# A change to a kernel

A Trainium2 kernel in raw Bass. Each change is traced through the code before it is run; then its result is given, and at the end why.

## The inputs

From the reference program:

~~~python
kernel_name = 'mk_gnn_resnorm_d2_gnn_r8_237d4e'
~~~

The reference program's inputs, by name, type and shape:

~~~text
x: float32 [6250, 128]
src: int32 [100000]
dst: int32 [100000]
edge_attr_3: float32 [100000, 3]
edge_weight: float32 [100000]
L0_gnn_W_lin: float32 [128, 128]
L0_gnn_Wf1: float32 [50, 128]
L0_gnn_bf1: float32 [128]
L0_gnn_Wf2: float32 [128, 128]
L0_gnn_bf2: float32 [128]
L0_gnn_Wm1: float32 [128, 128]
L0_gnn_bm1: float32 [128]
L0_gnn_Wm2: float32 [128, 128]
L0_gnn_bm2: float32 [128]
L1_gnn_W_up0: float32 [32, 32]
L1_gnn_W_up1: float32 [32, 32]
L1_gnn_mlp_w0: float32 [8, 64]
L1_gnn_mlp_b0: float32 [64]
L1_gnn_mlp_w1: float32 [64, 64]
L1_gnn_mlp_b1: float32 [64]
L1_gnn_mlp_w2: float32 [64, 128]
L1_gnn_mlp_b2: float32 [128]
L1_gnn_W_out0: float32 [64, 32]
L1_gnn_W_out1: float32 [64, 32]
~~~

## The kernel

This version passes the check below. Parts that the changes do not touch are left out, as marked.

~~~python
from contextlib import ExitStack
import itertools
import math
import numpy as np
import concourse.bass as bass
from concourse import mybir
F32 = mybir.dt.float32
BF16 = mybir.dt.bfloat16
I32 = mybir.dt.int32
I16 = mybir.dt.int16
ALU = mybir.AluOpType
ACT = mybir.ActivationFunctionType
# ... lines 13 to 16 left out
SLOTS = 4
# ... lines 18 to 33 left out
def padded_edges(edges):
    return -(-edges // (SLOTS * HALF)) * SLOTS * HALF
# ... lines 36 to 46 left out
class Half:
    def __init__(self, rel, count, counter=None):
        self.rel, self.count, self.counter = rel, count, counter or Counter()
        self.slot, self.pair_slot, self.parity = rel % SLOTS, rel // 2 % 2, rel % 2
# ... lines 51 to 54 left out
    def number(self, scale=1, plus=0):
        return self.counter.value(SLOTS * scale, self.rel * scale + plus)
    def upto(self, back=0):
        return self.counter.value(SLOTS, self.rel + 1 - back)
    def pair_upto(self, back=0):
        return self.counter.value(SLOTS // 2, self.rel // 2 + 1 - back)
    def pair(self):
        return self.counter.value(SLOTS // 2, self.rel // 2)
    def uses(self, scale, back=0):
        return self.counter.value(scale, (self.rel // SLOTS + 1 - back) * scale)
# ... lines 65 to 67 left out
def all_halves(iterations, step, behind):
    count = iterations * SLOTS
    for n in range(count + behind):
        step(Half(n, count))
def for_halves(eng, iterations, step, behind, alone=()):
    count = iterations * SLOTS
    written = sorted(set(range(min(2, iterations))) | set(alone))
    for n, here in enumerate(written):
        for i in range(here * SLOTS, (here + 1) * SLOTS):
            step(Half(i, count))
        end = (written + [iterations])[n + 1]
        if end > here + 1:
            with eng.Fori(here + 1, end) as it:
                counter = Counter(eng, it, here + 1)
                for s in range(SLOTS):
# ... lines 83 to 86 left out
    def __init__(self, rel, tiles, rows, counter=None):
        self.rel, self.tiles, self.rows, self.counter = rel, tiles, rows, counter or Counter()
# ... lines 89 to 121 left out
class Rows:
    def __init__(self, layer, engine, chunk, start, apart, rows, halves):
        self.layer, self.engine, self.chunk = layer, engine, chunk
        self.start, self.apart, self.rows = start, apart, rows
        self.first = start + apart + 2
        self.count = (halves - 2 - self.first) // apart + 1
# ... lines 128 to 131 left out
    def iterations(self):
        return [(self.first + k * self.apart) // SLOTS for k in range(self.count)]
# ... lines 134 to 141 left out
def complete_after(edges, nodes, halves):
    whole = nodes // (UNIT_TILES * P)
    ends = [edges / HALF * math.sqrt((u + 1) * UNIT_TILES * P / nodes) for u in range(whole)]
    return [min(2 * math.ceil((e + 1.5) / 2), halves) for e in ends] + [halves]
def build(nc, x, src, dst, edge_attr, edge_weight, W_lin, Wf1, bf1, Wf2, bf2, Wm1, bm1, Wm2, bm2,
# ... lines 147 to 149 left out
    iterations = edges // (SLOTS * HALF)
    halves = iterations * SLOTS
    chunks = halves * HALF_CHUNKS
    pairs = halves // 2
# ... lines 154 to 157 left out
    complete = complete_after(edges, nodes, halves)
    early = [u for u in units if complete[u.rel] < halves]
# ... lines 160 to 165 left out
    row_halves = [Rows(0, "sp", 3, 16, 22, 12, halves),
                  Rows(0, "act", 2, 16, 32, 8, halves),
                  Rows(1, "sp", 3, 16, 18, 15, halves),
                  Rows(1, "act", 2, 16, 20, 13, halves)]
# ... lines 170 to 178 left out
    near_dram = nc.dram_tensor("near_lengths", (halves, HALF), F32).ap()
# ... lines 180 to 185 left out
    ident = sb("ident", [P, P])
# ... lines 187 to 215 left out
    bases = sb("bases", [1, halves], I32)
# ... lines 217 to 223 left out
    sent = sb("sent", [P, SLOTS, HALF_CHUNKS, P])
# ... lines 225 to 254 left out
    bank = [ctx.enter_context(nc.psum_tensor(f"bank{i}", [P, HALF], F32)) for i in range(8)]
    quads = [b[:, :].rearrange("p (j c) -> p j c", j=4) for b in bank]
    filtA = [bank[i] for i in (0, 1, 6, 7)]
    filtB = quads[2:4]
    filt1 = [quads[i] for i in (1, 2, 3, 6)]
# ... lines 260 to 299 left out
    def edge_sems(layer):
        by_dma = {"r_in": sems(f"L{layer}_r_in", 2), "landed": sems(f"L{layer}_landed", SLOTS)}
        own = (("squared", "basis", "capped", "exped", "logged", "soft"),
               ("act1", "filt2", "act2", "dots", "scaled", "dot", "ways"))[layer]
        return by_dma | {k: sem(f"L{layer}_{k}") for k in
                         ("filt1", "filt", "msg", "window", "added") + own}
# ... lines 306 to 313 left out
    def output_bank(u):
        return quads[0 if u is units[-1] else 7]
# ... lines 316 to 350 left out
    def _(pool):
        g = nc.gpsimd
        g.memset(ident[:], 0.0).then_inc(s_pool, 1)
        pool.wait_ge(s_pool, 1)
        g.affine_select(out=ident[:], in_=ident[:], compare_op=ALU.not_equal, fill=1.0, base=0,
# ... lines 356 to 393 left out
        def gather(sm, table, layer):
            for n in range(halves):
                if n >= SLOTS:
                    pool.wait_ge(sm["msg"], n - SLOTS + 1)
                for j in range(HALF_CHUNKS):
# ... lines 399 to 403 left out
                    pool.indirect_dma_start(sent[:, n % SLOTS, j, :], None, table,
                                            bass.IndirectOffsetOnAxis(pick, 0))\
                        .then_inc(sm["landed"][n % SLOTS], 16)
# ... lines 407 to 412 left out
    def _(sp):
# ... lines 414 to 463 left out
        def load_basis(h):
# ... lines 465 to 467 left out
            wait(sp, L0["filt1"], read)
# ... lines 469 to 499 left out
        for u in units:
# ... lines 501 to 507 left out
            if u.rel == len(units) - 3:
                sp.wait_ge(s_const, 8)
                sp.wait_ge(d_near, 16)
                load_basis(Half(0, halves))
        all_halves(iterations, move_basis, 2)
        def load_embedding(h):
# ... lines 514 to 516 left out
            wait(sp, L1["filt1"], h.pair_upto(2))
# ... lines 518 to 530 left out
        for n in range(SLOTS):
            load_embedding(Half(n, halves))
        store_units(units, s_rows, v_dram, table_rows, s_table)
        for n in range(SLOTS, halves):
            load_embedding(Half(n, halves))
# ... lines 536 to 540 left out
    def _(act):
# ... lines 542 to 552 left out
        def copy_product(sm, u):
# ... lines 554 to 556 left out
            a.activation(rows_out[slot][0:u.rows, 0:u.tiles, :],
                         quads[2 + u.slot][0:u.rows, 0:u.tiles, :], ACT.Copy)\
# ... lines 559 to 609 left out
        def place_rows(layer, sm, n):
            for r in rows_of_layer(layer):
# ... lines 612 to 615 left out
                wait(act, sm["msg"], n - SLOTS + 1)
                a.activation(sent[:, n % SLOTS, r.chunk, :], by_rows[r.engine][:, k % 2, :],
# ... lines 618 to 671 left out
        def layer1(h):
            place_rows(1, L1, h.rel - 2)
            if h.parity == 0 and h.real():
                g = h.pair_slot
                wait(act, L1["filt1"], h.pair_upto())
# ... lines 677 to 683 left out
                    wait(act, L1["filt"], b.upto(3))
                    a.activation(h2[:, g, :], bank[0][:], ACT.Silu, bias=b1_c)\
                        .then_inc(L1["act2"], 1)
            u = early_at(h.rel - 8)
            if u is not None:
                wait(act, dense1["moments"], u.upto())
                a.preload_act_table_set("natural_log_exp_and_others")
                root(dense1, u)
                a.preload_act_table_set("silu_and_others")
            own_rows(1, h, v_dram)
        all_halves(iterations, layer1, 1)
        a.preload_act_table_set("natural_log_exp_and_others")
        for u in late:
            root(dense1, u)
        all_roots(dense1_any)
    @block.tensor
    def _(pe):
        t_ = nc.tensor
        pe.wait_ge(s_ident, 1)
        pe.wait_ge(d_wlin, 16)
        t_.transpose(bank[6][:, 0:P], W_lin_sb[:], ident[:]).then_inc(s_wT, 1)
        turns = [0]
        def turn_rows(rows):
            if turns[0] >= 2:
                pe.wait_ge(s_turned, turns[0] - 1)
            for j, r in enumerate(rows):
                last = t_.transpose(quads[6 + turns[0] % 2][:, j, 0:pairs], r,
                                    ident[0:pairs, 0:pairs])
            last.then_inc(s_turn, 1)
            turns[0] += 1
        def turn_all(tile_rows):
            for j in range(0, pair_chunks, 4):
                turn_rows([tile_rows[:, (j + i) * P:(j + i + 1) * P] for i in range(4)])
        pe.wait_ge(s_wTc, 1)
        def turn_unit(sm, u):
            pe.wait_ge(d_x[u.rel // 2], 16 * min(2, len(units) - u.rel // 2 * 2))
            wait(pe, sm["copied"], u.upto(2))
            for t in range(u.tiles):
                last = t_.transpose(bank[u.slot][:, t * P:t * P + u.rows], row_tile(u, t),
                                    ident[0:u.rows, 0:u.rows])
            last.then_inc(sm["turned"], 1)
        def product_unit(sm, u, weight):
            wait(pe, sm["copied"], u.upto())
            wait(pe, sm["ready"], u.upto(2))
            for t in range(u.tiles):
                last = t_.matmul(quads[2 + u.slot][0:u.rows, t, :],
                                 unit_T[:, u.slot, t * P:t * P + u.rows], weight[:],
                                 start=True, stop=True)
            last.then_inc(sm["product"], 1)
        for u in units:
            turn_unit(table0, u)
            if u.rel >= 1:
                product_unit(table0, units[u.rel - 1], W_linT)
            if u.rel == 6:
                pe.wait_ge(s_dve, 1)
                turn_all(src_f)
        product_unit(table0, units[-1], W_linT)
        pe.wait_ge(s_dve, 3)
        turn_all(rel2)
        pe.wait_ge(s_fits, 1)
        pe.wait_ge(s_const, 1)
        pe.wait_ge(s_turned, 4)
        t_.matmul(bank[6][0:1, 0:1], fits_row[:], ones[0:pairs, :], start=True, stop=True)\
            .then_inc(s_flag, 1)
        def turn_ways(part):
            c, first = part // 2, part % 2 * 4
            if part == 0:
                pe.wait_ge(d_rows[3], 16)
            wait(pe, s_ways_copied, part)
            for j in range(first, first + 4):
                last = t_.transpose(quads[3][:, j - first, 0:pairs],
                                    attr[:, j * P * 3 + c:((j + 1) * P - 1) * 3 + c + 1:3],
                                    ident[0:pairs, 0:pairs])
            last.then_inc(s_ways_turned, 1)
        def bias_onto(out_bank, n_tiles, rows, which, start, stop):
            return t_.matmul(out_bank[0:rows, 0:n_tiles, :], ones_bf[0:3, 0:rows],
                             bias3[0:3, which:which + 1, :].broadcast_to([3, n_tiles, P]),
                             start=start, stop=stop, skip_group_check=True)
        def products(out_bank, n_tiles, rows, lhs, weight, start, stop):
            for j in range(n_tiles):
# ... lines 764 to 769 stand in the diff
            b = h.before(2)
            wait(pe, sm["added"], b.upto())
            ps = winps[p][:, :].rearrange("p (k n) -> p k n", n=WINDOW)
            for k in range(outputs):
                for j in range(HALF_CHUNKS):
                    last = t_.matmul(ps[:, k, :], msg[:, p, j, k * P:(k + 1) * P],
                                     onehot[:, p, j, :], start=(j == 0),
                                     stop=(j == HALF_CHUNKS - 1))
            last.then_inc(sm["window"], 1)
        def every_window(sm, ev, h, outputs):
            p = h.parity
            first = h.number(all_windows // 2)
            with pe.Fori(1, all_windows // 2 + 1) as i:
                use = pe.snap(i + first)
                wait(pe, sm["msg"], h.upto())
                for q in range(2):
                    ps = winps[q][:, :].rearrange("p (k n) -> p k n", n=WINDOW)
                    pe.wait_ge(ev["onehot"][q], use)
                    pe.wait_ge(ev["added"][q], use)
                    for k in range(outputs):
                        for j in range(HALF_CHUNKS):
                            last = t_.matmul(ps[:, k, :], msg[:, p, j, k * P:(k + 1) * P],
                                             onehot[:, q, j, :], start=(j == 0),
                                             stop=(j == HALF_CHUNKS - 1))
                    last.then_inc(ev["window"][q], 1)
        def after(h, k):
            return Half(h.rel + k, h.count, h.counter)
        def hidden0(h):
            o = after(h, 1)
            wait(pe, L0["basis"], h.pair_upto())
            b = o.before(SLOTS)
            wait(pe, L0["soft"], b.upto())
            for part in range(2):
                cs = slice(part * HALF // 2, (part + 1) * HALF // 2)
                for q in (h, o):
                    rows = slice(q.parity * SPREAD, q.parity * SPREAD + RADIAL)
                    last = t_.matmul(filtA[q.slot][:, cs], Wf1_sb[rows, :],
                                     basis[rows, q.pair_slot, cs], start=True, stop=True,
                                     skip_group_check=True)
                    if part == 1:
                        last.then_inc(L0["filt1"], 1)
        def filter0(h):
            p = h.parity
            b = h.before(1)
            wait(pe, L0["msg"], b.upto())
            wait(pe, L0["soft"], h.upto())
            products(filtB[0], HALF_CHUNKS, P, lambda j: hid[:, p, j * P:(j + 1) * P],
                     Wf2_sb[:], True, False)
            bias_onto(filtB[0], HALF_CHUNKS, P, 0, False, True).then_inc(L0["filt"], 1)
        def hidden1(h):
            g = h.pair_slot
            wait(pe, L1["r_in"][g], h.uses(16))
            b = h.before(2)
            wait(pe, L1["act2"], b.pair_upto())
            t_.matmul(bank[0][:, :], w0_sb[:], emb_in[:, g, :], start=True, stop=True)\
                .then_inc(L1["filt1"], 1)
        def second1(h):
            g = h.pair_slot
            wait(pe, L1["act1"], h.pair_upto())
            t_.matmul(bank[0][:, :], w1_sb[:], h1[:, g, :], start=True, stop=True)\
                .then_inc(L1["filt2"], 1)
        def filter1(h):
            o = after(h, 1)
            g = h.pair_slot
            b = o.before(SLOTS)
            wait(pe, L1["msg"], b.upto())
            wait(pe, L1["act2"], h.pair_upto())
            for j in range(HALF_CHUNKS):
                for q in (h, o):
                    rows = slice(q.parity * HIDDEN, (q.parity + 1) * HIDDEN)
                    t_.matmul(filt1[q.slot][:, j, :], h2[rows, g, j * P:(j + 1) * P],
                              w2_sb[rows, :], start=(j == 0), stop=False, skip_group_check=True)
            for q in (h, o):
                three = slice(q.parity * HIDDEN, q.parity * HIDDEN + 3)
                t_.matmul(filt1[q.slot], ones_bf[three, :],
                          bias3[three, 2:3, :].broadcast_to([3, HALF_CHUNKS, P]),
                          start=False, stop=True, skip_group_check=True).then_inc(L1["filt"], 1)
        def first_unit(sm, u, out_bank):
            wait(pe, L0["added"], complete[u.rel] if sm is dense0 else halves)
            t_.matmul(out_bank[:, 0:u.cols], Wm1_sb[:], sums[:, 0, unit_cols(u)],
                      start=True, stop=True).then_inc(sm["first"], 1)
        def features(out_quads, u):
            t_.matmul(out_quads[0:u.rows, 0:u.tiles, :], ident[0:u.rows, 0:u.rows],
                      x_sb[0:u.rows, u.rel * UNIT_TILES:u.rel * UNIT_TILES + u.tiles, :],
                      start=True, stop=False, skip_group_check=True)
        def ahead_of_second(u, out_quads):
            features(out_quads, u)
            bias_onto(out_quads, u.tiles, u.rows, 1, False, False)
        def second_unit(sm, u, out_quads):
            wait(pe, sm["hidden"], u.upto())
            products(out_quads, u.tiles, u.rows,
                     lambda t: unit_hid[u.slot][:, t * P:t * P + u.rows], Wm2_sb[:], False, True)\
                .then_inc(sm["second"], 1)
        def turn_new(sm, u, out_bank):
            wait(pe, sm["normed"], u.upto())
            for t in range(u.tiles):
                last = t_.transpose(out_bank[:, t * P:t * P + u.rows], row_tile(u, t),
                                    ident[0:u.rows, 0:u.rows])
            last.then_inc(sm["turned"], 1)
        def turn_tiles(u, out_bank):
            for t in range(u.tiles):
                pe.wait_ge(s_tiles, t + 1)
                last = t_.transpose(out_bank[:, t * P:t * P + u.rows], row_tile(u, t),
                                    ident[0:u.rows, 0:u.rows])
            last.then_inc(dense0["turned"], 1)
        def up_unit(sm, u, out_quads):
            wait(pe, sm["copied"], u.upto())
            pe.wait_ge(d_up, 16 * 21)
            for t in range(u.tiles):
                last = t_.matmul(out_quads[0:u.rows, t, :],
                                 unit_T[:, u.slot, t * P:t * P + u.rows], W_up_sb[:],
                                 start=True, stop=True)
            last.then_inc(sm["product"], 1)
        def layer0(h):
            if ways_at(h) is not None and ways_at(h) < 6:
                turn_ways(ways_at(h))
            if h.parity == 0 and h.real():
# ... lines 887 to 892 stand in the diff
                filter0(b)
            u = early_at(h.rel - 7)
            if u is not None:
                wait(pe, s_rows, u.upto(1))
                first_unit(dense0, u, bank[3])
            u = early_at(h.rel - 9)
            if u is not None:
                wait(pe, dense0["hidden"], u.upto())
                ahead_of_second(u, quads[3])
                second_unit(dense0, u, quads[3])
            u = early_at(h.rel - 11)
            if u is not None and u is not early[-1]:
                turn_new(dense0, u, bank[3])
            u = early_at(h.rel - 12)
            if u is not None and u is not early[-1]:
                up_unit(dense0, u, quads[3])
        def finish0():
            a, b, c = early[-1], late[0], late[1]
            turn_new(dense0, a, bank[3])
            first_unit(dense0, b, bank[0])
            first_unit(dense0, c, bank[1])
            up_unit(dense0, a, quads[3])
            ahead_of_second(b, quads[6])
# ... lines 916 to 923 stand in the diff
            for u in units:
                first_unit(dense0_any, u, bank[0])
                ahead_of_second(u, quads[6])
                second_unit(dense0_any, u, quads[6])
                wait(pe, dense0_any["saved"], u.upto())
            for u in units:
                turn_new(dense0_any, u, bank[0])
                up_unit(dense0_any, u, quads[6])
                wait(pe, s_rows, u.upto())
        def output_unit(sm, u, out_quads):
            if sm is dense1_any:
                pe.wait_ge(L1["added"], halves)
            if sm is dense1_any or u not in late:
                features(out_quads, u)
            wait(pe, L1["added"], complete[u.rel] if sm is dense1 else halves)
            pe.wait_ge(s_weights, 2)
            for t in range(u.tiles):
                first = (u.rel * UNIT_TILES + t) * P
                for k, w in enumerate((W_outA, W_outB)):
                    last = t_.matmul(out_quads[0:u.rows, t, :], sums[:, k, first:first + u.rows],
                                     w[:], start=False, stop=t == u.tiles - 1 and k == 1,
                                     skip_group_check=True)
            last.then_inc(sm["second"], 1)
        def outputs_any():
            for u in units:
                output_unit(dense1_any, u, quads[6])
                wait(pe, dense1_any["saved"], u.upto())
        def layer1(h):
            if h.parity == 0 and h.real():
                hidden1(h)
            b = h.before(1)
            if h.parity == 1 and b.real():
                second1(b)
            b = h.before(3)
            if b.parity == 0 and b.real():
                filter1(b)
            b = h.before(5)
            if b.real():
                if b.rel == halves - 1:
# ... lines 963 to 968 stand in the diff
                wait(pe, s_done, u.upto(1))
                output_unit(dense1, u, output_bank(u))
        def layer0_any(h):
            if ways_at(h) == 0:
                for part in range(6):
                    turn_ways(part)
            if h.parity == 0:
                hidden0(h)
            filter0(h)
            every_window(L0, every[0], h, 1)
        def layer1_any(h):
            if h.parity == 0:
                hidden1(h)
                second1(h)
                filter1(h)
            every_window(L1, every[1], h, 2)
        def tables_read(sm):
            pe.wait_ge(sm["ready"], last_unit + 1)
        tables_read(table0)
        pe.wait_ge(d_weights, 16 * 5)
        pe.wait_ge(d_bparts, 48)
        pe.wait_ge(s_flag, 2)
        flag = pe.value_load(sorted_flag[0:1, 0:1], min_val=0, max_val=1)
        with pe.If(flag):
            all_halves(iterations, layer0, 6)
            finish0()
        with pe.Else():
            pe.wait_ge(s_dve, 2)
            turn_all(dst_f[:, :])
            for_halves(pe, iterations, layer0_any, 0, range(2, 6))
            units_any()
        flag = pe.value_load(sorted_flag[0:1, 0:1], min_val=0, max_val=1)
        with pe.If(flag):
            all_halves(iterations, layer1, 5)
            for u in late:
                output_unit(dense1, u, output_bank(u))
        with pe.Else():
            for_halves(pe, iterations, layer1_any, 0)
            outputs_any()
    @block.vector
    def _(dve):
        v = nc.vector
        steps = [0]
        def then(ins):
            steps[0] += 1
            ins.then_inc(s_own, 1)
            dve.wait_ge(s_own, steps[0])
        turned = [0]
        def copy_turn(tile_T):
            for j in (0, 4):
                turned[0] += 1
                dve.wait_ge(s_turn, turned[0])
                v.tensor_copy(tile_T[:, :, j:j + 4].rearrange("p g j -> p j g"),
                              quads[6 + (turned[0] - 1) % 2][:, :, 0:pairs]).then_inc(s_turned, 1)
        for w_sb in (w0_sb, w1_sb, W_up_sb, W_outA, W_outB):
            last = v.memset(w_sb[:], 0.0)
        last.then_inc(s_blocks, 1)
        dve.wait_ge(d_rows[0], 16)
        v.tensor_copy(src_f, src_i[:]).then_inc(s_dve, 1)
        dve.wait_ge(d_rows[1], 16)
        v.tensor_copy(dst_f[:], dst_i[:]).then_inc(s_dve, 1)
        dve.wait_ge(s_dve, 2)
        d3 = dst_f[:, :].rearrange("g (a b) -> g a b", b=HALF)
        v.tensor_tensor(rel_f, d3, d3[:, :, 0:1].broadcast_to([pairs, 2, HALF]),
                        ALU.subtract).then_inc(s_dve, 1)
        dve.wait_ge(d_rows[2], 16)
        then(v.tensor_scalar(beyond, wt_rows, 1.0, FAR, ALU.is_gt, ALU.mult))
        v.scalar_tensor_tensor(out=wt_rows, in0=wt_rows, scalar=0.0, in1=beyond, op0=ALU.max,
                               op1=ALU.add).then_inc(s_near, 1)
        dve.wait_ge(s_const, 8)
        delta = np.float32(CUTOFF) / np.float32(RADIAL - 1)
        number = neg_centers
        then(v.tensor_scalar(pair_no[:], number[:], 0.0, None, ALU.add))
        then(v.tensor_scalar(pair_no[SPREAD:P, :], number[SPREAD:P, :], float(SPREAD), None,
                             ALU.add))
        then(v.tensor_scalar(is_radial[:], number[:], float(RADIAL), None, ALU.is_lt))
        then(v.tensor_scalar(is_bessel[:], number[:], float(RADIAL), None, ALU.is_ge))
        then(v.tensor_scalar(exp_bias[:], number[:], -float(RADIAL), -1.0 / (BESSEL - 1), ALU.add,
                             ALU.mult))
        then(v.tensor_tensor(exp_bias[:], exp_bias[:], is_bessel[:], ALU.mult))
# ... lines 1049 to 1103 left out
        def cap0(h):
# ... lines 1105 to 1107 left out
            wait(dve, L0["filt1"], h.upto())
# ... lines 1109 to 1118 left out
        def rows_there(layer, sm, h):
            last = h.counter.start * SLOTS + h.rel
            fewer = sum(len(chunks_by_rows(layer, n)) for n in range(h.slot, last + 1, SLOTS))
            wait(dve, sm["landed"][h.slot],
                 h.counter.value(64, (h.rel // SLOTS + 1) * 64 - 16 * fewer))
# ... lines 1124 to 1126 left out
        def msg0(h):
# ... lines 1128 to 1132 left out
            v.tensor_tensor(msg[:, p, :, 0:P], filtB[0], sent[:, h.slot], ALU.mult)\
                .then_inc(L0["msg"], 1)
        def msg1(h):
            p = h.parity
            filt = filt1[h.slot].rearrange("p j (i m) -> p j i m", m=MUL)
# ... lines 1138 to 1167 left out
        def loop_layer(step, lag):
# ... lines 1169 to 1175 left out
            count = iterations * SLOTS
            for first in range(-lag, count, SLOTS):
                values = load_bases(max(first, 0), min(first + SLOTS, count) - max(first, 0))
                for i in range(first, min(first + SLOTS, count)):
                    step(Half(i + lag, count), values[i - max(first, 0)] if i >= 0 else None)
        def copy_way(part):
            c, first = part // 2, part % 2 * 4
            dve.wait_ge(s_ways_turned, part + 1)
            v.tensor_copy(dirT[:, :, first:first + 4, c].rearrange("p g j -> p j g"),
                          quads[3][:, :, 0:pairs]).then_inc(s_ways_copied, 1)
# ... lines 1186 to 1256 left out
        def finish0():
# ... lines 1258 to 1262 left out
            copy_rows(dense0, a, quads[3])
# ... lines 1264 to 1268 left out
            statistics(dense0, b, quads[6])
            statistics(dense0, c, quads[7])
            dve.wait_ge(dense0["inverse"], b.rel + 1)
            for t in range(b.tiles):
                v.tensor_scalar(row_tile(b, t), quads[6][0:b.rows, t, :],
# ... lines 1274 to 1276 left out
            normed_unit(c, quads[7])
            copy_turned(dense0, b, bank[0])
            copy_turned(dense0, c, bank[1])
            copy_rows(dense0, b, quads[6])
            copy_rows(dense0, c, quads[7])
# ... lines 1282 to 1285 left out
        def units_any():
# ... lines 1287 to 1289 left out
            for u in units:
# ... lines 1291 to 1301 left out
                statistics(dense0_any, u, quads[6])
                save_unit(dense0_any, u, quads[6])
            dve.wait_ge(dense0_any["inverse"], 1)
            for u in units:
# ... lines 1306 to 1308 left out
                copy_rows(dense0_any, u, quads[6])
# ... lines 1310 to 1313 left out
        def outputs_any():
            dve.wait_ge(dense1["inverse"], len(units))
            for u in units:
                statistics(dense1_any, u, quads[6])
                save_unit(dense1_any, u, quads[6])
# ... lines 1319 to 1322 left out
        def layer0(h, base):
# ... lines 1324 to 1334 left out
            if b4.real():
                one_hots(b4, L0)
                if h.rel == halves + 3:
# ... lines 1338 to 1349 left out
            if u is not None:
                assert h.rel < halves + 3
# ... lines 1352 to 1354 left out
            if u is not None:
                statistics(dense0, u, quads[3])
            u = early_at(h.rel - 11)
            if u is not None:
                normed_unit(u, quads[3])
# ... lines 1360 to 1363 left out
            if u is not None and u is not early[-1]:
                copy_rows(dense0, u, quads[3])
# ... lines 1366 to 1495 left out
~~~

## The check

Each version is built for the chip and then run in the instruction-level simulator with its race detector on. The run must end, and the outputs must be finite and agree with the reference within bounds. A version can fail by a data race, a semaphore race, a deadlock, NaN or inf, wrong values, a read of memory that it has not written, or a refusal by the build. The simulator fills memory that was never written with NaN and refuses most reads of bytes that still belong to an earlier tile. The race detector takes semaphore waits and drains, with what follows from them, as order. Queue order serves between TensorE's matmuls and transposes, except in the row-tile case below; on another engine it does not order a compute instruction's write after an earlier compute instruction's read, whatever the distance. It also counts as data races, when nothing orders them, two engines on one PSUM bank and 32-partition quadrant, reads included; two matmuls from different row tiles of one tiling mode into one bank and quadrant; and two Pool instructions in which different Q7 cores both read or both write the same 16 partitions, the cores being counted from each operand's start partition. A wait on an engine's compute instruction covers its earlier compute instructions. Most reads of SBUF or PSUM bytes last written under another tensor's name are refused, padding included.

## Change 1, to the kernel above

~~~diff
--- before.py
+++ after.py
@@ -764,6 +764,9 @@
                 last = t_.matmul(out_bank[0:rows, j, :], lhs(j), weight, start=start and j == 0,
                                  stop=stop and j == n_tiles - 1, skip_group_check=True)
             return last
+        def idle_products(out_quads, n):
+            for i in range(n):
+                t_.matmul(out_quads[:, i % 4, :], ident[:], ident[:], start=True, stop=True)
         def window_sums(sm, h, outputs):
             p = h.parity
             wait(pe, sm["msg"], h.upto())
@@ -887,6 +890,8 @@
                 hidden0(h)
             b = h.before(5)
             if b.real():
+                if b.rel == halves - 1:
+                    idle_products(quads[1], 10)
                 window_sums(L0, b, 1)
             b = h.before(3)
             if b.real():
@@ -916,8 +921,10 @@
             second_unit(dense0, b, quads[6])
             ahead_of_second(c, quads[7])
             second_unit(dense0, c, quads[7])
+            idle_products(filtB[0], 6)
             turn_tiles(b, bank[0])
             turn_new(dense0, c, bank[1])
+            idle_products(filtB[0], 2)
             up_unit(dense0, b, quads[6])
             up_unit(dense0, c, quads[7])
         def units_any():
@@ -963,6 +970,7 @@
                     wait(pe, s_done, len(early))
                     for u in late:
                         features(output_bank(u), u)
+                    idle_products(filt1[(halves - 2) % SLOTS], 7)
                 window_sums(L1, b, 2)
             u = early_at(h.rel - 6)
             if u is not None:
~~~

### Trace

1. Hunks in order.
- Hunk 1 defines `idle_products(out_quads, n)`: n matmuls ident × ident into `out_quads[:, i % 4, :]`, start and stop both True, no semaphore.
- Hunk 2, layer0 at b.rel == halves - 1: 10 of them into `quads[1]`, bank 1, before the last `window_sums`.
- Hunk 3, finish0: 6, then 2, into `filtB[0]` = `quads[2]`, bank 2.
- Hunk 4, layer1 at b.rel == halves - 1: 7 into `filt1[(halves - 2) % SLOTS]`.

2. Are the operands legal? `ident` is [P, P] in SBUF, and `features` already uses it as the stationary operand beside `x_sb`. The output is [128, 128], one quarter of a bank, since `quads` splits 512 columns by j=4. For n=10, i % 4 gives 0,1,2,3,0,1,2,3,0,1, so it stays in bounds. PE waited for `s_ident` at its start, so ident is written. The data are zeros and ones, so no NaN arises.

3. Bank 1 in layer0. Here h.rel = halves + 4, inside the `all_halves(iterations, layer0, 6)` range, which ends at halves + 5. The last hidden0 write to `filtA[1]` is for half halves - 3, because halves is a multiple of 4. Could a reader of that half still be running? `filter0` for half halves - 1 was issued at h.rel = halves + 2 and executed `wait(pe, L0["soft"], h.upto())`, that is soft >= halves. `hidden0` reuses a filtA bank on the strength of soft alone (`o.before(SLOTS)`), so soft is the final step over the bank. Half halves - 3 is covered with two halves to spare.

4. Next user of bank 1: `first_unit(dense0, c, bank[1])` in finish0, with start=True, on PE. MATMULs complete in program order, and both use all 128 rows, so no row-tile split arises. Its readers wait for `first`, incremented by that later matmul. The idle group leaves has_written bits set; start=True clears them over the bank before the overwrite. Early units use bank 3 in the printed PE code, so none has a result waiting in bank 1.

5. Bank 2 in finish0. The last filter0 output, half halves - 1, is read by DVE in `msg0` (`filtB[0], sent[...]`, incrementing msg). The last `window_sums` waits `sm["msg"], h.upto()` = halves, and it precedes finish0 in PE order. So that read is over before either idle batch. The surrounding work uses banks 0, 1, 3, 6 and 7: `statistics` on 6 and 7, `copy_turned` on 0, 1 and 3, `copy_rows` on 3, 6 and 7. None shares bank 2. The left-out DVE and ACT lines cannot be inspected, but no printed PE write puts anything for them in bank 2 at this stage. The table product in `quads[2 + u.slot]` is older: `tables_read(table0)` waited for all of ready.

6. Do the idle bits in bank 2 hurt layer1? `filter1` writes slot 1 there with start=(j == 0), clearing the bank. Its first j=0 matmul clears, and j=1..3 find clear bits and overwrite. Its rows 64 to 127 form a smaller tile than the full array. The collision rule concerns different row tiles of one tiling mode, and the full array mode has a single tile. The same bank took a K=128 product followed by a K=3 bias in filter0, so the full array mode and a smaller one meet there already.

7. Bank of hunk 4. (halves - 2) % 4 = 2, so `filt1[2]` = `quads[3]`, bank 3. It held half halves - 2. The idle batch sits before `window_sums(L1, b, 2)`, whose wait is msg >= halves. Is msg1 of half halves - 2 finished by then? The previous trip, h.rel = halves + 3, ran window_sums for half halves - 2 and waited msg >= halves - 1. The count is one per half, as `n - SLOTS + 1` in gather and place_rows shows. So msg1 for halves - 2 is done. Half halves - 1 may still be read, but in `filt1[3]`, bank 6, which is untouched. The late features go to banks 7 and 0.

8. Group bookkeeping: idle matmuls omit skip_group_check, but each opens and closes its own group. Bank 1's earlier products ended with stop=True, bank 2's with the bias stop=True and bank 3's with stop=True over the whole quad. `up_unit` likewise makes checked writes to bank 3 after second_unit's skipped groups. No group is open.

9. Semaphores: no increment or wait is added, so no threshold moves and no cycle can form. The unsorted branch is unchanged.

10. Weighing: the riskiest access is the bank 3 write in layer1, ahead of the last msg wait, closed by the previous window's msg >= halves - 1. The remaining doubt is an unseen user of bank 1 or 2. The forecast is a pass.

Verdict before the run: it passes the check (chance of passing: 91 in 100).

### Result

The version passed the check.

## Why change 1 passed

A near version failed with a data race:

~~~text
PsumBankConflict: PSUM bank conflict (core 0): PE WRITE(bank3) and the earlier DVE READ(bank3) both use PSUM bank 3, partitions 0-31, and nothing orders them: the earlier instruction is DVE instruction #1232 and engine PE is only synchronized with DVE instructions through #1228.
Prior Instruction I-50066 : DVE BNStats out=[dt.float32@stats_set+18:[[48, 128], [1, 6]]] in=[dt.float32@bank3_set+384:[[512, 128], [1, 128]]]  update:S[den0_stats]++1
[cut]
~~~

From that version to this one:

~~~diff
--- before.py
+++ after.py
@@ -892,5 +892,5 @@
             if b.real():
                 if b.rel == halves - 1:
-                    idle_products(filtB[1], 10)
+                    idle_products(quads[1], 10)
                 window_sums(L0, b, 1)
             b = h.before(3)
@@ -922,8 +922,8 @@
             ahead_of_second(c, quads[7])
             second_unit(dense0, c, quads[7])
-            idle_products(filtB[1], 6)
+            idle_products(filtB[0], 6)
             turn_tiles(b, bank[0])
             turn_new(dense0, c, bank[1])
-            idle_products(filtB[1], 2)
+            idle_products(filtB[0], 2)
             up_unit(dense0, b, quads[6])
             up_unit(dense0, c, quads[7])
~~~

The easiest place to break it is the PSUM bank chosen for the unguarded idle products. In layer 0, bank 3 carries the early units: PE writes it in `second_unit(dense0, u, quads[3])` and DVE reads it in `statistics(dense0, u, quads[3])`. PE is held for those reads only later, at the latest by `wait(pe, sm["normed"], u.upto())` in `turn_new`.

The near version wrote `filtB[1]`, which is `quads[3]`. The message shows a DVE BNStats read of bank 3, updating `den0_stats`, with PE synchronized only through DVE #1228 while the read is #1232. It does not name the PE instruction. Likely it is the batch before the last `window_sums`, since the finish0 batches follow `turn_new(dense0, a, bank[3])`.

Here `quads[1]` is bank 1, whose last filter readers precede `wait(pe, L0["soft"], h.upto())`, provided `soft` is the last step, as its reuse in `hidden0` implies. `filtB[0]` is bank 2, last read by `msg0` and closed by `wait(pe, sm["msg"], h.upto())` in the last `window_sums`.

The deciding rule, from the PSUM skill page and the message, is that two engines on one bank and quadrant need order, reads included. A chip run is not shown.

The trace in hindsight. The forecast was right. Steps 3 and 5 decided it: soft at halves frees bank 1, and msg at halves frees bank 2. Step 3 inferred from the reuse wait in `hidden0` that soft is the last reader's count; the vector lines are left out. Step 6 took rows 64 to 127 without a printed HIDDEN. Step 5 rested partly on unseen DVE and ACT lines. The pass settles for the simulator that no unseen access to banks 1 and 2 conflicts. Step 10 ranked the layer 1 write into bank 3 riskiest; the near run shows that the layer 0 bank choice was the more fragile one, which step 4 touched by placing early units in bank 3.

To carry over. When unguarded filler matmuls are added to a PSUM bank, list every engine that still reads that bank at that point, including other phases interleaved in the loop, and find the wait already executed on TensorE that covers the last read.
